# A change to a kernel

A Trainium2 kernel in raw Bass. Each change is traced through the code before it is run; then its result is given, and at the end why.

## The inputs

The reference program's inputs, by name, type and shape:

~~~text
x: float32 [6250, 256]
src: int32 [200000]
dst: int32 [200000]
L0_gnn_W: float32 [3, 256, 256]
L0_gnn_al: float32 [3, 8, 32]
L0_gnn_ar: float32 [3, 8, 32]
L0_gnn_b: float32 [3, 256]
L0_mix_Wq: float32 [256, 256]
L0_mix_Wkv: float32 [512, 256]
L0_mix_Wproj: float32 [256, 256]
L0_mix_bproj: float32 [256]
L0_ffn_gamma: float32 [256]
L0_ffn_beta: float32 [256]
L0_ffn_Wr: float32 [256, 8]
L0_ffn_br: float32 [8]
L0_ffn_W1: float32 [8, 256, 512]
L0_ffn_b1: float32 [8, 512]
L0_ffn_W2: float32 [8, 512, 256]
L0_ffn_b2: float32 [8, 256]
~~~

## The kernel

This version passes the check below. Parts that the changes do not touch are left out, as marked.

~~~python
import numpy as np
import concourse.bass as bass
from concourse import mybir
from contextlib import ExitStack
F32 = mybir.dt.float32
BF16 = mybir.dt.bfloat16
I32 = mybir.dt.int32
U32 = mybir.dt.uint32
ALU = mybir.AluOpType
ACT = mybir.ActivationFunctionType
AX = mybir.AxisListType
P = 128
N = 6250
E = 200000
C = 256
H = 8
D = C // H
LAYERS = 3
NT = -(-N // P)
NP = NT * P
CH = 4
SLOT = CH * P
RING = 4
CELL = 64
CELLS = -(-E // (CELL * P))
EP = CELLS * CELL * P
NO_NODE = 65536
BIG = 4096
EXT = C + 3 * H
MSG = H * (D + 1)
ROW = MSG + 2 * H
UV = 2 * H
EXPERTS = 8
HID = 512
HB = HID // P
# ... lines 36 to 42 stand in the diff
    2 * P + 3 * NT + 1 + 2 * CELLS, 2 * P + 3 * NT + 2 + 2 * CELLS, 3 * P + 3 * NT + 2 + 2 * CELLS,
    4 * P + 3 * NT + 2 + 2 * CELLS)
K_ALL = K_NODE + NT + 1
def constants():
    k = np.zeros((P, K_ALL), np.float32)
    p = np.arange(P)[:, None]
    k[:, K_ID:K_IOTA] = np.eye(P)
    k[:, K_IOTA:K_BASE] = np.arange(P)
# ... lines 51 to 61 left out
def build(nc, a, out):
    es = ExitStack()
    with es:
        def sb(name, shape, dt=F32):
            return es.enter_context(nc.sbuf_tensor(name, shape, dt))
        def sem(name):
            return es.enter_context(nc.semaphore(name))
# ... lines 69 to 73 left out
        ident, iota = kc[:, K_ID:K_IOTA], kc[:, K_IOTA:K_BASE]
        ones = kc[:, K_ONE:K_ONE + P]
        node = kc[:, K_NODE:K_ALL]
        base, valid = kc[:, K_BASE:K_VALID], kc[:, K_VALID:K_CELL]
# ... lines 78 to 84 left out
        w1 = sb("w1", [P, EXPERTS, 2, HID])
        w2 = sb("w2", [P, EXPERTS, HB, C])
        b1 = sb("b1", [P, EXPERTS * HB])
        b2 = sb("b2", [EXPERTS, C])
        wr = sb("wr", [P, 2, EXPERTS])
# ... lines 90 to 92 left out
        uv = sb("uv", [P, NT, UV])
        uvb = sb("uvb", [P, 3, NT + 1, UV], BF16)
        meta = sb("meta", [P, RING, CH, 2], I32)
        dstb = sb("dstb", [P, RING, SLOT], I32)
        gat = sb("gat", [P, RING, CH, ROW])
        dl = sb("dl", [P, CH])
        sel = sb("sel", [P, CH, P])
        selT = sb("selT", [P, CH, P], BF16)
        lg2 = sb("lg2", [P, CH, UV])
        lg = sb("lg", [P, CH, H])
        ex = sb("ex", [P, CH, H])
        msg = sb("msg", [P, CH, MSG])
        zb = sb("zb", [P, MSG], BF16)
        ctl = sb("ctl", [1, NT, 4], I32)
        small = sb("small", [P, 512])
        ismall = sb("ismall", [P, 64], I32)
# ... lines 109 to 114 left out
        xn = sb("xn", [P, 2, C])
        xT = sb("xT", [P, 2, 2, P])
        hrow = sb("hrow", [P, 2, ROW])
        rec = sb("rec", [P, H])
        region = sb("region", [P, 3456])
        dcell = region[:, 0:CELLS * CELL].bitcast(I32).rearrange("p (a b) -> p a b", b=CELL)
        albc = region[:, 1600:1600 + LAYERS * C].rearrange("p (l c) -> p l c", c=C)
# ... lines 122 to 127 stand in the diff
        vx = region[:, 1792:1792 + C + 1]
        ctxm = region[:, 2060:2316].rearrange("p (b n) -> p b n", b=2)
        ksx = region[:, 2316:2572].rearrange("p (b n) -> p b n", b=2)
        qTs = region[:, 2572:2828].rearrange("p (b n) -> p b n", b=2)
        den = region[:, 2828:3084]
        ats = region[:, 3084:3340]
# ... lines 134 to 140 stand in the diff
            return x.rearrange("p (h d) -> p h d", h=H)
        bank = [es.enter_context(nc.psum_tensor(f"bank{i}", [P, 512], F32)) for i in range(8)]
        acc = bank[0]
        uv_p = bank[2]
        tp = bank[3]
        hp = bank[4]
        x_in, k_in, w_in, d_in, late_in = map(sem, ("x_in", "k_in", "w_in", "d_in", "late_in"))
        ext_ready, var_ready, std_ready, flags_ready, flagsT_ready, slots_ready, sums_ready, ctl_ready = map(
            sem, ("ext_ready", "var_ready", "std_ready", "flags_ready", "flagsT_ready", "slots_ready", "sums_ready",
                  "ctl_ready"))
        ctl_out, ctl_in, zeros_ready = sem("ctl_out"), sem("ctl_in"), sem("zeros_ready")
        xn_ready, xn_free, xT_psum, xT_ready = map(sem, ("xn_ready", "xn_free", "xT_psum", "xT_ready"))
# ... lines 153 to 164 stand in the diff
                  "ctx_done", "ctx_ready"))
        qT_in, at_psum, ats_ready, o_psum, o_free = map(sem, ("qT_in", "at_psum", "ats_ready", "o_psum", "o_free"))
        f_var, f_std, f_var2, f_std2 = map(sem, ("f_var", "f_std", "f_var2", "f_std2"))
        f_xn, f_tp, f_xT, f_lg, f_d, f_t, f_w, f_wT_p, f_wT, f_b2, f_h, f_g, f_y, f_yd, f_acc = map(
            sem, ("f_xn", "f_tp", "f_xT", "f_lg", "f_d", "f_t", "f_w", "f_wT_p", "f_wT", "f_b2", "f_h", "f_g",
                  "f_y", "f_yd", "f_acc"))
        f_out = [sem("f_out0"), sem("f_out1")]
        ROWS = [[16 * (NT // 2 + 2), 16 * (NT // 2 + 1)]] + [[16 * (NT + 1), 0]] * (LAYERS - 1)
        LATE = 12
        FRONT, BACK = range(0, CH // 2), range(CH // 2, CH)
        block = es.enter_context(nc.Block())
        def tile_ctl(eng, T):
# ... lines 177 to 182 stand in the diff
        TOTAL_MAX = NT * SLOTS_MAX
        @block.sync
        def _(sp):
            sp.dma_start(dcell, a["dst"].rearrange("(p a b) -> p a b", p=P, b=CELL)).then_inc(d_in, 16)
            sp.dma_start(kc[:], a["consts"]).then_inc(k_in, 16)
            sp.dma_start(res[:], a["x"].rearrange("(t p) c -> p t c", p=P)).then_inc(x_in, 16)
            for l in range(LAYERS):
                sp.dma_start(wext[:, l, :, 0:C], a["W"][l].rearrange("(k p) c -> p k c", p=P)).then_inc(w_in, 16)
            sp.dma_start(albc, a["al"].rearrange("(a l) c -> a l c", a=1).to_broadcast([P, LAYERS, C])).then_inc(w_in, 16)
            sp.dma_start(arbc, a["ar"].rearrange("(a l) c -> a l c", a=1).to_broadcast([P, LAYERS, C])).then_inc(w_in, 16)
            for dst, src in ((b_bc[:], a["b"].rearrange("(a l) c -> a l c", a=1).to_broadcast([P, LAYERS, C])),
# ... lines 194 to 199 left out
                             (w2[:, :, :, :], a["W2"].rearrange("e (k p) c -> p e k c", p=P)),
                             (b1[:], a["b1"]), (b2[:], a["b2"]), (gb[:], a["gb"]),
                             (wr[:], a["Wr"].rearrange("(k p) c -> p k c", p=P))):
                sp.dma_start(dst, src).then_inc(late_in, 16)
            sp.wait_ge(ctl_ready, 1)
            sp.dma_start(ctl_d, ismall[0:NT, 4:8]).then_inc(ctl_out, 16)
            sp.wait_ge(ctl_out, 16)
            sp.dma_start(ctl[:], ctl_d.rearrange("(a t) c -> a t c", a=1)).then_inc(ctl_in, 16)
            sp.wait_ge(ctl_in, 16)
# ... lines 209 to 215 stand in the diff
                                 a["dst"][bass.ds(edge, SLOT)].rearrange("(a e) -> a e", a=1).to_broadcast([P, SLOT])
                                 ).then_inc(dst_in[l], 16)
# ... lines 218 to 223 stand in the diff
                    with sp.Fori(0, n_T) as k:
                        edge = nc.s_assert_within(start + k * SLOT, 0, EP - SLOT,
                                                  skip_runtime_bounds_check_because="a tile's slots end inside the padding")
                        load_slot(edge, before + k)
                rounds = sp.value_load(ctl[0:1, 0:1, 3:4].rearrange("a b c -> a (b c)"), min_val=12, max_val=TOTAL_MAX // RING)
                load_slot(0, rounds * RING + RING)
            for b in range(2):
                sp.sem_inc(f_out[b], 16)
            def store(T, b):
                sp.wait_ge(f_acc, T + 1)
                sp.dma_start(out[bass.ds(T * P, P), :], yacc[:, b, :]).then_inc(f_out[b], 16)
# ... lines 235 to 237 left out
                store(2 * i + 2, 0)
            for b in range(2):
                sp.wait_ge(f_out[b], ROWS[0][b])
        @block.gpsimd
        def _(pool):
            pool.memset(zb[:], 0.0).then_inc(zeros_ready, 1)
            pool.memset(hrow[:], 1.0).then_inc(zeros_ready, 1)
# ... lines 245 to 255 stand in the diff
                def announce(r, turn):
                    pool.wait_ge(slot_in[l][r], 16 * CH * turn)
                    pool.sem_inc(gathered[l], 1)
# ... lines 259 to 277 stand in the diff
        def _(act):
            def row_copy(T, b, l, turn):
                act.wait_ge(row_out[l][b], 16 * turn)
                act.wait_ge(h_done[l], T + 1)
                act.activation(by_head(hrow[:, b, 0:MSG])[:, :, 0:D], hp[:, 0:C].rearrange("p (h d) -> p h d", h=H), ACT.Copy)
                act.activation(hrow[:, b, MSG:ROW], hp[:, C:C + UV], ACT.Copy)
                act.activation(eler[:, bass.ds(T, 1), :].rearrange("p a c -> p (a c)"), hp[:, C:EXT], ACT.Copy).then_inc(hp_free[l], 1)
                act.drain()
                act.dma_start(table[l][bass.ds(T * P, P), :], hrow[:, b, :]).then_inc(row_out[l][b], 16)
            for b in range(2):
                act.sem_inc(row_out[0][b], 16)
                act.sem_inc(xT_out[b], 16)
            act.sem_inc(hp_free[0], 1)
# ... lines 291 to 293 left out
            def first(T, b, turn):
                act.wait_ge(xT_out[b], 16 * turn)
                act.wait_ge(xT_psum, T + 1)
                act.activation(xT[:, b, :, :].rearrange("p a b -> p (a b)"), tp[:, 0:C], ACT.Copy).then_inc(xT_ready, 1)
                act.wait_ge(xT_ready, T + 1)
                act.dma_start(xnT_d[bass.ds(T, 1), :, :].rearrange("a p c -> (a p) c"),
                              xT[:, b, :, :].rearrange("p a b -> p (a b)")).then_inc(xT_out[b], 16)
# ... lines 301 to 307 left out
            for l in range(LAYERS):
                if l + 1 < LAYERS:
                    act.sem_inc(row_out[l + 1][0], 16)
                    act.sem_inc(hp_free[l + 1], 1)
                if l == 0:
                    act.sem_inc(q_out, 16)
                act.wait_ge(ctl_in, 16)
                with act.Fori(0, NT) as T:
                    n_T, before = tile_ctl(act, T)
                    if l == 0:
                        act.dma_start(xnTs.rearrange("p b n -> p (b n)"),
                                      xnT_d[bass.ds(T, 1), :, :].rearrange("a p c -> (a p) c")).then_inc(xnT_in, 16)
                    if l == 1:
                        act.dma_start(qTs.rearrange("p b n -> p (b n)"),
                                      qT_d[bass.ds(T, 1), :, :].rearrange("a p c -> (a p) c")).then_inc(qT_in, 16)
# ... lines 323 to 329 stand in the diff
                        act.activation(vx[:, 0:C], bank[5][:, C:2 * C], ACT.Copy).then_inc(v_ready, 1)
                        act.wait_ge(neg_ready, T + 1)
                        act.activation(epos, neg, ACT.Exp).then_inc(exp_ready, 1)
                        act.wait_ge(kq_ready, T + 1)
                        act.dma_start(qT_d[bass.ds(T, 1), :, :].rearrange("a p c -> (a p) c"), kq[:, C:2 * C]).then_inc(q_out, 16)
                    if l + 1 < LAYERS:
                        act.wait_ge(xoT_psum[l], T + 1)
                        act.activation(xT[:, 0, :, :].rearrange("p a b -> p (a b)"), tp[:, 0:C], ACT.Copy).then_inc(xoT_ready[l], 1)
                        row_copy(T, 0, l + 1, T + 1)
                if l == 0:
                    act.wait_ge(q_out, 16 * (NT + 1))
            act.wait_ge(late_in, 16 * LATE)
            act.wait_ge(f_var, 1)
# ... lines 343 to 364 stand in the diff
            dve.wait_ge(w_in, 16 * (LAYERS + 2))
            hv = hit[:, 0:LAYERS * 2 * C].rearrange("p (l k c) -> p l k c", l=LAYERS, k=2)
            hr = hit[:, 0:LAYERS * 2 * C].rearrange("p (l h d) -> p l h d", l=LAYERS * 2, h=H)
            wflat = wext[:, :, :, :].rearrange("p l k c -> p (l k) c")
            for src, at in ((albc, C), (arbc, C + UV)):
                for l in range(LAYERS):
                    dve_v.tensor_tensor(hv[:, l], wext[:, l, :, 0:C], src[:, l:l + 1, :].to_broadcast([P, 2, C]), ALU.mult)
# ... lines 372 to 374 left out
            dve_v.tensor_scalar(wflat[:, :, C + H:C + UV], wflat[:, :, C:C + H], SLOPE, None, ALU.mult).then_inc(ext_ready, 1)
# ... lines 376 to 385 left out
            def res_tile(T):
                return res[:, bass.ds(T, 1), :].rearrange("p a c -> p (a c)")
# ... lines 388 to 390 left out
            dve_v.tensor_scalar(rstd[:], mv[:, :, 1], EPS, None, ALU.add).then_inc(var_ready, 1)
# ... lines 392 to 413 left out
            dve.sem_inc(flags_ready, 1)
# ... lines 415 to 434 left out
            dve_v.tensor_copy(lf[0:NT, 3:4], ismall[0:NT, 1:2]).then_inc(slots_ready, 1)
# ... lines 436 to 447 left out
            dve_v.tensor_tensor(ismall[0:NT, 5:6], lf[0:NT, 0:1], lf[0:NT, 3:4], ALU.add).then_inc(ctl_ready, 1)
            dve.wait_ge(std_ready, 1)
            dve_v.reciprocal(rstd[:], rstd[:])
            dve.drain()
            def first(T, b):
                dve.wait_ge(xn_free, T + 1)
                dve_v.tensor_scalar(xn[:, b, :], res_tile(T), mv[:, bass.ds(T, 1), 0:1].rearrange("p a b -> p (a b)"),
                                    rstd[:, bass.ds(T, 1)], ALU.subtract, ALU.mult).then_inc(xn_ready, 1)
            first(0, 0)
# ... lines 457 to 462 stand in the diff
                dve_v.tensor_reduce(small[:, H:2 * H], ext[:, 0:H, :], AX.X, ALU.min)
# ... lines 464 to 483 stand in the diff
                c = hit[:, 0:NT * H].rearrange("p (t h) -> p t h", h=H)
                dve_v.tensor_tensor(c, u, v, ALU.max)
                dve.drain()
                dve_v.tensor_tensor(u, er, c, ALU.subtract)
                dve_v.tensor_scalar(v, er, SLOPE, None, ALU.mult)
                dve.drain()
                dve_v.tensor_tensor(v, v, c, ALU.subtract)
                dve.drain()
                flat = uv[:, :, :].rearrange("p t c -> p (t c)")
                rest = hit[:, 1024:1024 + NT * UV]
                part = [uvb[:, i, 0:NT, :].rearrange("p t c -> p (t c)") for i in range(3)]
                dve_v.tensor_copy(part[0], flat)
                dve.drain()
                dve_v.tensor_tensor(rest, flat, part[0], ALU.subtract)
                dve.drain()
                dve_v.tensor_copy(part[1], rest)
# ... lines 500 to 506 stand in the diff
                reference_logits(l)
                dve.drain()
                dve.sem_inc(slot_free[l], RING - 1)
                dve.sem_inc(acc_free[l], 1)
                dve.wait_ge(ctl_in, 16)
                if l == 1:
                    dve.sem_inc(o_free, 1)
# ... lines 514 to 516 left out
                def selectT(n, T):
                    dve.wait_ge(meta_ready[l], n + 1)
                    dve_v.tensor_scalar(selT[:, :, :], dstb[:, bass.ds(n % RING, 1), :].rearrange("p a (e c) -> p (a c) e", c=CH),
                                        node[:, bass.ds(T, 1)], None, ALU.is_equal).then_inc(selT_ready[l], 1)
                def place(n, T):
                    dve.wait_ge(meta_ready[l], n + 1)
                    if not isinstance(n, int):
                        dve.wait_ge(sel_ready[l], CH * n)
                    dve_v.tensor_scalar(dl[:], meta[:, bass.ds(n % RING, 1), :, 1:2].rearrange("p a c w -> p (a c w)"),
                                        base[:, bass.ds(T, 1)], None, ALU.subtract).then_inc(slot_free[l], 1)
                    dve.drain()
                def select(n, chunks):
                    for c in chunks:
                        if not isinstance(n, int):
                            dve.wait_ge(agg_done[l], CH * n + c + 1)
                        dve_v.tensor_scalar(sel[:, c, :], iota, dl[:, c:c + 1], None, ALU.is_equal).then_inc(sel_ready[l], 1)
# ... lines 533 to 535 left out
                dve.sem_inc(agg_done[l], CH)
                with dve.Fori(0, NT) as T:
                    n_T, before = tile_ctl(dve, T)
                    with dve.Fori(0, n_T) as k:
                        n = before + k
                        rows = gat[:, bass.ds(n % RING, 1), :, :].rearrange("p a c w -> p (a c) w")
                        dve.wait_ge(uv_ready[l], n + 1)
                        dve.wait_ge(gathered[l], n + 1)
# ... lines 544 to 546 left out
                        dve_v.tensor_tensor(lg[:], lg2[:, :, 0:H], lg2[:, :, H:UV], ALU.max).then_inc(logit_ready[l], 1)
                        selectT(n + 1, next_tile(T, k, n_T))
                        select(n, BACK)
                        dve.wait_ge(ex_ready[l], n + 1)
                        for c in range(CH):
                            last = dve_v.tensor_tensor(
                                by_head(msg[:, c, :]), by_head(rows[:, c, 0:MSG]),
                                ex[:, c, :].unsqueeze(2).to_broadcast([P, H, D + 1]), ALU.mult).then_inc(msg_ready[l], 1)
# ... lines 555 to 576 left out
                    if l == 0:
# ... lines 578 to 582 left out
                        dve_v.scalar_tensor_tensor(kq[:, C:2 * C], tp[:, C:2 * C], 0.0, epos[:, C:2 * C], ALU.max, ALU.add).then_inc(kq_ready, 1)
                    if l == 1:
# ... lines 585 to 589 left out
                        dve_v.tensor_tensor(ats, bank[5][:, 0:C], den, ALU.mult).then_inc(ats_ready, 1)
                        dve.wait_ge(o_psum, T + 1)
                        dve_v.tensor_tensor(res_tile(T), res_tile(T), bank[6][:, 0:C], ALU.add).then_inc(o_free, 1)
                if l == 0:
# ... lines 594 to 599 left out
                    dve.sem_inc(ctx_ready, 1)
# ... lines 601 to 603 left out
            dve.sem_inc(f_var, 1)
# ... lines 605 to 607 left out
            with dve.Fori(0, NT // 7) as i:
# ... lines 609 to 615 left out
                dve.drain()
                for j in range(7):
                    dve_v.bn_aggr(bag[:, j, :], bst[:, j, :])
                dve.drain()
                dve_v.tensor_copy(mv2[:, bass.ds(7 * i, 7), :], bag[:])
                dve.drain()
            dve_v.tensor_scalar(rstd2[:], mv2[:, :, 1], EPS, None, ALU.add).then_inc(f_var2, 1)
# ... lines 623 to 647 stand in the diff
                dve.drain()
                dve_v.tensor_scalar(wf, iota[:, 0:EXPERTS], i8[:, 0:1], w12[:, 0:1], ALU.is_equal, ALU.mult)
# ... lines 650 to 670 stand in the diff
            pe.wait_ge(flags_ready, 1)
            fl = small[:, 128:128 + 2 * NT].rearrange("p (w t) -> p w t", w=2)
            pe.matmul(tp[0:NT, 0:P], fl[:, 0, :], ident, start=True, stop=True)
            pe.matmul(tp[0:NT, P:2 * P], fl[:, 1, :], ident, start=True, stop=True).then_inc(flagsT_ready, 1)
            pe.wait_ge(slots_ready, 1)
            n_f = small[0:NT, 243:244]
            pe.matmul(tp[0:NT, 256:257], kc[0:NT, K_TRI:K_TRI + NT], n_f, start=True, stop=True)
            pe.matmul(tp[0:NT, 257:258], ones[0:NT, 0:NT], n_f, start=True, stop=True).then_inc(sums_ready, 1)
# ... lines 679 to 681 left out
            pe.sem_inc(xn_free, 2)
            def project(T, l, b, s_before=None):
                pe.wait_ge(hp_free[l], T + 1)
                for k in range(2):
                    last = pe.matmul(hp[:, 0:EXT], xT[:, b, k, :], wext[:, l, k, :], start=(k == 0), stop=(k == 1))
                    if k == 0 and s_before is not None:
                        last.then_inc(s_before, 1)
                last.then_inc(h_done[l], 1)
            def turn_tile(src, s_done):
                pe.transpose(tp[:, 0:P], src[:, 0:P], ident)
                pe.transpose(tp[:, P:2 * P], src[:, P:C], ident).then_inc(s_done, 1)
# ... lines 693 to 697 left out
            pe.wait_ge(xn_ready, 1)
            turn_tile(xn[:, 0, :], xT_psum)
            with pe.Fori(0, NT // 2) as i:
                first(2 * i, 0)
                first(2 * i + 1, 1)
            pe.wait_ge(xT_ready, NT)
            project(NT - 1, 0, 0)
# ... lines 705 to 714 stand in the diff
                        for part in range(3):
                            last = pe.matmul(uv_p[:, c * UV:(c + 1) * UV], selT[:, c, :],
# ... lines 717 to 723 stand in the diff
                    for b in range(2):
                        zeros(bank[6 + b][:, 0:C + 1], True, False)
                prepare(0, 0)
                with pe.Fori(0, NT) as T:
                    n_T, before = tile_ctl(pe, T)
                    pe.wait_ge(acc_free[l], T + 1)
                    zeros(acc[:, 0:MSG], True, False)
                    with pe.Fori(0, n_T) as k:
                        n = before + k
                        prepare(n + 1, next_tile(T, k, n_T))
                        for c in range(CH):
                            pe.wait_ge(sel_ready[l], CH * n + c + 1)
                            pe.wait_ge(msg_ready[l], CH * n + c + 1)
                            pe.matmul(acc[:, 0:MSG], sel[:, c, :], msg[:, c, :], start=False, stop=False).then_inc(agg_done[l], 1)
                    zeros(acc[:, 0:MSG], False, True).then_inc(acc_done[l], 1)
                    if l == 0:
# ... lines 740 to 742 left out
                        for o in range(2):
                            for c in range(2):
                                last = pe.matmul(tp[:, C + o * P:C + (o + 1) * P], wqT[:, c, o * P:(o + 1) * P], xnTs[:, c, :],
                                                 start=(c == 0), stop=(c == 1))
                        last.then_inc(mix_psum, 1)
                    if l == 1:
                        pe.wait_ge(ctx_ready, 1)
                        pe.wait_ge(qT_in, 16 * (T + 1))
                        for b in range(2):
                            pe.matmul(bank[5][:, b * P:(b + 1) * P], ctxm[:, b, :], qTs[:, b, :], start=True, stop=True)
                            last = pe.matmul(bank[5][:, C + b * P:C + (b + 1) * P], ksx[:, b, :], qTs[:, b, :], start=True, stop=True)
                        last.then_inc(at_psum, 1)
                    if l == 0:
                        pe.wait_ge(kq_ready, T + 1)
                        pe.wait_ge(v_ready, T + 1)
                        for b in range(2):
                            last = pe.matmul(bank[6 + b][:, 0:C + 1], kq[:, b * P:(b + 1) * P], vx, start=False, stop=False)
                        last.then_inc(mix_free, 1)
                    if l + 1 < LAYERS:
                        pe.wait_ge(xo_ready[l], T + 1)
                        turn_tile(xn[:, 0, :], xoT_psum[l])
                        pe.wait_ge(xoT_ready[l], T + 1)
                        project(T, l + 1, 0)
                    if l == 1:
                        pe.wait_ge(ats_ready, T + 1)
                        pe.wait_ge(o_free, T + 1)
                        for b in range(2):
                            last = pe.matmul(bank[6][:, 0:C], ats[:, b * P:(b + 1) * P], wpT[:, b, :], start=(b == 0), stop=(b == 1))
                        last.then_inc(o_psum, 1)
# ... lines 772 to 808 stand in the diff
    v = {n: np.asarray(x) for n, x in inputs.items()}
    edges = np.zeros((EP, 2), np.int32)
    edges[:, 1] = NO_NODE
    edges[:E, 0] = v["src"]
    edges[:E, 1] = v["dst"]
    x = np.zeros((NP, C), np.float32)
    x[:N] = v["x"]
# ... lines 816 to 833 left out
~~~

## The check

Each version is built for the chip and then run in the instruction-level simulator with its race detector on. The run must end, and the outputs must be finite and agree with the reference within bounds. A version can fail by a data race, a semaphore race, a deadlock, NaN or inf, wrong values, a read of memory that it has not written, or a refusal by the build. The simulator fills memory that was never written with NaN and refuses most reads of bytes that still belong to an earlier tile.

## Change 1, to the kernel above

~~~diff
--- before.py
+++ after.py
@@ -36,7 +36,8 @@
 SLOPE = 0.2
 LEAK = 0.01
 EPS = 1e-5
-SAFE = 60.0
+R_LOGIT, R_MAX, R_INDEX, R_D, R_T, R_W12, R_W = 0, 8, 16, 24, 28, 32, 40
+SAFE = -1.0
 LOW = -1e30
 K_ID, K_IOTA, K_BASE, K_VALID, K_CELL, K_CINV, K_TRI, K_LAST, K_MASK, K_ONE, K_NODE = (
     0, P, 2 * P, 2 * P + NT + 1, 2 * P + 2 * NT + 1, 2 * P + 2 * NT + 1 + CELLS, 2 * P + 2 * NT + 1 + 2 * CELLS,
@@ -122,6 +123,8 @@
         arbc = region[:, 2400:2400 + LAYERS * C].rearrange("p (l c) -> p l c", c=C)
         hit = gat[:, :, :, :].rearrange("p a b c -> p (a b c)")
         xnTs = region[:, 0:256].rearrange("p (b n) -> p b n", b=2)
+        spanflag = ismall[0:1, 8:9]
+        seg = msg[:, :, :].rearrange("p c m -> p (c m)")[:, 0:H * P].rearrange("p (h n) -> p h n", h=H)
         neg = region[:, 256:768]
         epos = region[:, 768:1280]
         kq = region[:, 1280:1792]
@@ -134,7 +137,7 @@
         zt = region[:, 0:7 * C].rearrange("p (j c) -> p j c", j=7)
         gT = region[:, 0:1024].rearrange("p (s b n) -> p s b n", s=2, b=HB)
         yacc = region[:, 1024:1536].rearrange("p (s c) -> p s c", s=2)
-        rt = region[:, 1536:1700]
+        rt = region[:, 1536:1664].rearrange("p (s c) -> p s c", s=2)
         wT = region[0:EXPERTS, 1700:1828]
         mi8 = region[:, 1830:1838].bitcast(U32)
         def by_head(x):
@@ -153,12 +156,16 @@
         xT_out = [sem("xT_out0"), sem("xT_out1")]
         h_done, hp_free = ([sem(f"{n}{l}") for l in range(LAYERS)] for n in ("h_done", "hp_free"))
         row_out = [[sem(f"row_out{l}_{b}") for b in range(2)] for l in range(LAYERS)]
-        (uvb_ready, extremes, extremesT, spread, spread_done, meta_in, dst_in, slot_taken, meta_ready, gathered, slot_free, sel_ready, selT_ready, uv_ready, logit_ready, ex_ready, msg_ready, agg_done, acc_done, acc_free, xo_ready, xoT_psum,
-         xoT_ready) = (
+        (meta_in, dst_in, meta_ready, gathered, slot_free, sel_ready, selT_ready, uv_ready, logit_ready, ex_ready, msg_ready, agg_done, acc_done, acc_free) = (
             [sem(f"{n}{l}") for l in range(LAYERS)] for n in (
-                "uvb_ready", "extremes", "extremesT", "spread", "spread_done", "meta_in", "dst_in", "slot_taken", "meta_ready", "gathered", "slot_free",
+                "meta_in", "dst_in", "meta_ready", "gathered", "slot_free",
                 "sel_ready", "selT_ready", "uv_ready", "logit_ready", "ex_ready", "msg_ready",
-                "agg_done", "acc_done", "acc_free", "xo_ready", "xoT_psum", "xoT_ready"))
+                "agg_done", "acc_done", "acc_free"))
+        xo_ready, xoT_psum, xoT_ready = ([sem(f"{n}{l}") for l in range(LAYERS - 1)] for n in ("xo_ready", "xoT_psum", "xoT_ready"))
+        seg_free, seg_meta, seg_rows, seg_max, seg_turned = (
+            [sem(f"{n}{l}") for l in range(LAYERS)] for n in ("seg_free", "seg_meta", "seg_rows", "seg_max", "seg_turned"))
+        extremes, extremesT, spread, spread_done, span_ready, uvb_ready, slot_taken, seg_taken = map(
+            sem, ("extremes", "extremesT", "spread", "spread_done", "span_ready", "uvb_ready", "slot_taken", "seg_taken"))
         slot_in = [[sem(f"slot_in{l}_{r}") for r in range(RING)] for l in range(LAYERS)]
         xnT_in, mix_psum, neg_ready, exp_ready, v_ready, kq_ready, mix_free, q_out, ctx_done, ctx_ready = map(
             sem, ("xnT_in", "mix_psum", "neg_ready", "exp_ready", "v_ready", "kq_ready", "mix_free", "q_out",
@@ -177,6 +184,9 @@
             n = eng.value_load(ctl[0:1, bass.ds(T, 1), 1:2].rearrange("a b c -> a (b c)"), min_val=1, max_val=SLOTS_MAX)
             before = eng.value_load(ctl[0:1, bass.ds(T, 1), 2:3].rearrange("a b c -> a (b c)"), min_val=0, max_val=TOTAL_MAX)
             return n, before
+        def exact_tiles(eng, l):
+            eng.wait_ge(span_ready, l + 1)
+            return eng.value_load(spanflag, min_val=0, max_val=NT)
         def next_tile(T, k, n):
             return nc.s_assert_within(T + (k + 1) // n, 0, NT, skip_runtime_bounds_check_because="k < n")
         SLOTS_MAX = EP // SLOT + RING
@@ -209,7 +219,7 @@
             for l in range(LAYERS):
                 def load_slot(edge, n):
                     sp.wait_ge(slot_free[l], n + 1)
-                    sp.sem_inc(slot_taken[l], 1)
+                    sp.sem_inc(slot_taken, 1)
                     sp.dma_start(meta[:, bass.ds(n % RING, 1), :, :].rearrange("p a c w -> p (a c w)"),
                                  a["edges"][bass.ds(2 * edge, SLOT * 2)].rearrange("(p f) -> p f", p=P)).then_inc(meta_in[l], 16)
                     sp.dma_start(dstb[:, bass.ds(n % RING, 1), :].rearrange("p a e -> p (a e)"),
@@ -218,6 +228,16 @@
                     sp.wait_ge(meta_in[l], 16 * (n + 1))
                     sp.wait_ge(dst_in[l], 16 * (n + 1))
                     sp.sem_inc(meta_ready[l], 1)
+                with sp.Fori(0, exact_tiles(sp, l)) as T:
+                    n_T, before = tile_ctl(sp, T)
+                    start = sp.value_load(ctl[0:1, bass.ds(T, 1), 0:1].rearrange("a b c -> a (b c)"), min_val=0, max_val=EP)
+                    with sp.Fori(0, n_T) as k:
+                        edge = nc.s_assert_within(start + k * SLOT, 0, EP - SLOT,
+                                                  skip_runtime_bounds_check_because="a tile's slots end inside the padding")
+                        sp.wait_ge(seg_free[l], before + k + 1)
+                        sp.sem_inc(seg_taken, 1)
+                        sp.dma_start(meta[:, 0, :, :].rearrange("p c w -> p (c w)"),
+                                     a["edges"][bass.ds(2 * edge, SLOT * 2)].rearrange("(p f) -> p f", p=P)).then_inc(seg_meta[l], 16)
                 with sp.Fori(0, NT) as T:
                     n_T, before = tile_ctl(sp, T)
                     start = sp.value_load(ctl[0:1, bass.ds(T, 1), 0:1].rearrange("a b c -> a (b c)"), min_val=0, max_val=EP)
@@ -245,11 +265,11 @@
             pool.wait_ge(ctl_in, 16)
             rounds = pool.value_load(ctl[0:1, 0:1, 3:4].rearrange("a b c -> a (b c)"), min_val=12, max_val=TOTAL_MAX // RING)
             for l in range(LAYERS):
-                def gather(n, r):
+                def gather_rows(r, s_done):
                     for c in range(CH):
                         pool.indirect_dma_start(gat[:, r, c, :], None, table[l],
                                                 bass.IndirectOffsetOnAxis(meta[:, r, c, 0:1].bitcast(U32), 0)
-                                                ).then_inc(slot_in[l][r], 16)
+                                                ).then_inc(s_done, 16)
                 def ready(n):
                     pool.wait_ge(slot_free[l], n + 1)
                     pool.wait_ge(meta_ready[l], n + 1)
@@ -259,19 +279,25 @@
                 for b in range(2):
                     if ROWS[l][b]:
                         pool.wait_ge(row_out[l][b], ROWS[l][b])
+                with pool.Fori(0, exact_tiles(pool, l)) as T:
+                    n_T, before = tile_ctl(pool, T)
+                    with pool.Fori(0, n_T) as k:
+                        pool.wait_ge(seg_meta[l], 16 * (before + k + 1))
+                        pool.sem_inc(seg_taken, 1)
+                        gather_rows(0, seg_rows[l])
                 for n in range(2):
                     ready(n)
-                    gather(n, n)
+                    gather_rows(n, slot_in[l][n])
                 with pool.Fori(0, rounds) as i:
                     for j in range(RING):
                         n = RING * i + 2 + j
                         ready(n)
                         announce(j, i + 1)
-                        gather(n, (2 + j) % RING)
+                        gather_rows((2 + j) % RING, slot_in[l][(2 + j) % RING])
                 for j in range(2):
                     ready(RING * rounds + 2 + j)
                     announce(j, rounds + 1)
-                    gather(RING * rounds + 2 + j, 2 + j)
+                    gather_rows(2 + j, slot_in[l][2 + j])
                 for j in range(2, RING):
                     announce(j, rounds + 1)
         @block.scalar
@@ -323,7 +349,9 @@
                     with act.Fori(0, n_T) as k:
                         n = before + k
                         act.wait_ge(logit_ready[l], n + 1)
-                        act.activation(ex[:], lg[:], ACT.Exp).then_inc(ex_ready[l], 1)
+                        act.activation(ex[:], lg[:], ACT.Relu, scale=-1.0)
+                        act.drain()
+                        act.activation(ex[:], ex[:], ACT.Exp, scale=-1.0).then_inc(ex_ready[l], 1)
                     if l == 0:
                         act.wait_ge(mix_psum, T + 1)
                         act.wait_ge(mix_free, T + 1)
@@ -343,22 +371,39 @@
             act.activation(rstd[:], rstd[:], ACT.Sqrt).then_inc(f_std, 1)
             act.wait_ge(f_var2, 1)
             act.activation(rstd2[:], rstd2[:], ACT.Sqrt).then_inc(f_std2, 1)
-            with act.Fori(0, NT) as T:
+            def gelu(T, e):
+                act.wait_ge(f_h, EXPERTS * T + e + 1)
+                for k in range(HB):
+                    last = act.activation(gT[:, e % 2, k, :], bank[5 + e % 2][:, k * P:(k + 1) * P], ACT.Gelu,
+                                          bias=b1[:, e * HB + k:e * HB + k + 1])
+                last.then_inc(f_g, 1)
+            def to_features(T, b):
                 act.wait_ge(f_tp, T + 1)
                 for c in range(2):
-                    act.activation(xT[:, 0, c, :], tp[:, c * P:(c + 1) * P], ACT.Identity,
+                    act.activation(xT[:, b, c, :], tp[:, c * P:(c + 1) * P], ACT.Identity,
                                    bias=gb[:, 2 + c:3 + c], scale=gb[:, c:c + 1]).then_inc(f_xT, 1)
+            def router_tanh(T, b):
                 act.wait_ge(f_d, T + 1)
-                act.activation(rt[:, 40:41], rt[:, 24:25], ACT.Tanh, scale=0.5).then_inc(f_t, 1)
+                act.activation(rt[:, b, R_T:R_T + 1], rt[:, b, R_D:R_D + 1], ACT.Tanh, scale=0.5).then_inc(f_t, 1)
+            def weights_copy(T):
+                act.wait_ge(f_wT_p, T + 1)
+                act.activation(wT, bank[7][0:EXPERTS, 0:P], ACT.Copy).then_inc(f_wT, 1)
+            def expert_tile(T, b, following):
                 for e in range(EXPERTS):
-                    if e == 1:
-                        act.wait_ge(f_wT_p, T + 1)
-                        act.activation(wT, hp[0:EXPERTS, 128:256], ACT.Copy).then_inc(f_wT, 1)
-                    act.wait_ge(f_h, EXPERTS * T + e + 1)
-                    for k in range(HB):
-                        last = act.activation(gT[:, e % 2, k, :], bank[5 + e % 2][:, k * P:(k + 1) * P], ACT.Gelu,
-                                              bias=b1[:, e * HB + k:e * HB + k + 1])
-                    last.then_inc(f_g, 1)
+                    gelu(T, e)
+                    if following and e == 2:
+                        to_features(T + 1, 1 - b)
+                    if following and e == 5:
+                        router_tanh(T + 1, 1 - b)
+                    if following and e == 6:
+                        weights_copy(T + 1)
+            to_features(0, 0)
+            router_tanh(0, 0)
+            weights_copy(0)
+            with act.Fori(0, NT // 2) as i:
+                expert_tile(2 * i, 0, True)
+                expert_tile(2 * i + 1, 1, True)
+            expert_tile(NT - 1, 0, False)
         @block.vector
         def _(dve):
             dve_v = nc.vector
@@ -457,6 +502,33 @@
             with dve.Fori(0, NT // 2) as i:
                 first(2 * i + 1, 1)
                 first(2 * i + 2, 0)
+            def exact_maxima(l):
+                dve.sem_inc(seg_free[l], 1)
+                with dve.Fori(0, exact_tiles(dve, l)) as T:
+                    n_T, before = tile_ctl(dve, T)
+                    dve_v.memset(seg, LOW)
+                    with dve.Fori(0, n_T) as k:
+                        dve.wait_ge(seg_rows[l], 16 * CH * (before + k + 1))
+                        dve_v.tensor_scalar(dl[:], meta[:, 0, :, 1:2].rearrange("p c w -> p (c w)"),
+                                            base[:, bass.ds(T, 1)], None, ALU.subtract)
+                        dve.drain()
+                        for c in range(CH):
+                            dve_v.tensor_scalar(sel[:, c, :], iota, dl[:, c:c + 1], LOW, ALU.not_equal, ALU.mult)
+                        dve.drain()
+                        for c in range(CH):
+                            for h in range(H):
+                                dve_v.scalar_tensor_tensor(seg[:, h, :], sel[:, c, :], gat[:, 0, c, MSG + h:MSG + h + 1],
+                                                           seg[:, h, :], ALU.add, ALU.max)
+                            dve.drain()
+                        dve.sem_inc(seg_free[l], 1)
+                    dve.sem_inc(seg_max[l], 1)
+                    dve.wait_ge(seg_turned[l], T + 1)
+                    for b in range(2):
+                        dve_v.tensor_reduce(small[:, 96 + b * H // 2:96 + (b + 1) * H // 2],
+                                            bank[6 + b][:, :].rearrange("p (h e) -> p h e", h=H // 2), AX.X, ALU.max)
+                    dve.drain()
+                    dve_v.tensor_copy(uv[:, bass.ds(T, 1), 0:H].rearrange("p a h -> p (a h)"), small[:, 96:96 + H])
+                    dve.drain()
             def reference_logits(l):
                 ext = eler[:, :, :].rearrange("p t c -> p c t")
                 dve_v.tensor_reduce(small[:, 0:H], ext[:, 0:H, :], AX.X, ALU.max)
@@ -464,20 +536,27 @@
                 dve.drain()
                 dve_v.tensor_scalar(small[:, H:2 * H], small[:, H:2 * H], -1.0, None, ALU.mult)
                 dve.drain()
-                dve.sem_inc(extremes[l], 1)
-                dve.wait_ge(extremesT[l], 1)
+                dve.sem_inc(extremes, 1)
+                dve.wait_ge(extremesT, l + 1)
                 dve_v.tensor_reduce(small[0:2 * H, 16:17], tp[0:2 * H, 0:P], AX.X, ALU.max)
                 dve.drain()
                 dve_v.tensor_scalar(small[0:2 * H, 32:48], ident[0:2 * H, 0:2 * H], small[0:2 * H, 16:17], None, ALU.mult)
                 dve.drain()
-                dve.sem_inc(spread[l], 1)
-                dve.wait_ge(spread_done[l], 1)
+                dve.sem_inc(spread, 1)
+                dve.wait_ge(spread_done, l + 1)
                 dve_v.tensor_copy(small[:, 64:80], tp[:, 0:2 * H])
                 dve.drain()
+                dve_v.tensor_tensor(small[:, 80:80 + H], small[:, 64:64 + H], small[:, 64 + H:80], ALU.add)
+                dve_v.tensor_copy(uv[:, :, 0:H], small[:, 64:64 + H].unsqueeze(1).to_broadcast([P, NT, H]))
+                dve.drain()
+                dve_v.tensor_reduce(small[:, 88:89], small[:, 80:80 + H], AX.X, ALU.max)
+                dve.drain()
+                dve_v.tensor_scalar(spanflag, small[0:1, 88:89], SAFE, float(NT), ALU.is_gt, ALU.mult).then_inc(span_ready, 1)
+                exact_maxima(l)
                 er = eler[:, :, 2 * H:3 * H]
                 u, v = uv[:, :, 0:H], uv[:, :, H:UV]
                 hb = [P, NT, H]
-                dve_v.tensor_tensor(u, er, small[:, 64:64 + H].unsqueeze(1).to_broadcast(hb), ALU.add)
+                dve_v.tensor_tensor(u, u, er, ALU.add)
                 dve.drain()
                 dve_v.tensor_scalar(v, u, SLOPE, None, ALU.mult)
                 dve.drain()
@@ -500,7 +579,7 @@
                 dve.drain()
                 dve_v.tensor_tensor(rest, rest, part[1], ALU.subtract)
                 dve.drain()
-                dve_v.tensor_copy(part[2], rest).then_inc(uvb_ready[l], 1)
+                dve_v.tensor_copy(part[2], rest).then_inc(uvb_ready, 1)
             dve_v.memset(uvb[:, :, NT, :], 0.0)
             for l in range(LAYERS):
                 dve.wait_ge(hp_free[l], NT + 1)
@@ -623,25 +702,27 @@
             dve.wait_ge(f_std2, 1)
             dve_v.reciprocal(rstd2[:], rstd2[:])
             dve.drain()
-            def expert_tile(T, b, turn):
-                z = xn[:, 0, :]
+            def normalise(T, b):
+                z = xn[:, b, :]
                 dve_v.tensor_scalar(z, res_tile(T), mv[:, bass.ds(T, 1), 0:1].rearrange("p a b -> p (a b)"),
                                     rstd[:, bass.ds(T, 1)], ALU.subtract, ALU.mult)
                 dve.drain()
                 dve_v.tensor_scalar(z, z, mv2[:, bass.ds(T, 1), 0:1].rearrange("p a b -> p (a b)"),
                                     rstd2[:, bass.ds(T, 1)], ALU.subtract, ALU.mult).then_inc(f_xn, 1)
-                lgt, mx, i8, d, t, w12, wf = (rt[:, 0:8], rt[:, 8:16], rt[:, 16:24], rt[:, 24:25], rt[:, 40:41],
-                                              rt[:, 42:44], rt[:, 48:56])
-                tmp = rt[:, 56:64]
+            def largest_two(T, b):
+                lgt, mx, i8 = (rt[:, b, at:at + 8] for at in (R_LOGIT, R_MAX, R_INDEX))
                 dve.wait_ge(f_lg, T + 1)
                 dve_v.tensor_tensor(lgt, hp[:, 0:EXPERTS], br[:], ALU.add)
                 dve.drain()
                 dve_v.max(mx, lgt)
                 dve.drain()
                 dve_v.max_index(mi8, mx, lgt)
-                dve_v.tensor_tensor(d, mx[:, 0:1], mx[:, 1:2], ALU.subtract).then_inc(f_d, 1)
+                dve_v.tensor_tensor(rt[:, b, R_D:R_D + 1], mx[:, 0:1], mx[:, 1:2], ALU.subtract).then_inc(f_d, 1)
                 dve.drain()
                 dve_v.tensor_copy(i8, mi8)
+            def weights(T, b):
+                i8, t, w12 = rt[:, b, R_INDEX:R_INDEX + 8], rt[:, b, R_T:R_T + 1], rt[:, b, R_W12:R_W12 + 2]
+                wf, tmp = rt[:, b, R_W:R_W + EXPERTS], rt[:, b, R_LOGIT:R_LOGIT + EXPERTS]
                 dve.wait_ge(f_t, T + 1)
                 dve_v.tensor_scalar(w12[:, 0:1], t, 0.5, 0.5, ALU.mult, ALU.add)
                 dve_v.tensor_scalar(w12[:, 1:2], t, -0.5, 0.5, ALU.mult, ALU.add)
@@ -650,21 +731,32 @@
                 dve_v.tensor_scalar(tmp, iota[:, 0:EXPERTS], i8[:, 1:2], w12[:, 1:2], ALU.is_equal, ALU.mult)
                 dve.drain()
                 dve_v.tensor_tensor(wf, wf, tmp, ALU.add).then_inc(f_w, 1)
+            def expert_tile(T, b, turn, following):
+                if following:
+                    dve.wait_ge(f_tp, T + 1)
+                    normalise(T + 1, 1 - b)
                 dve.wait_ge(f_out[b], 16 * turn)
                 dve.wait_ge(f_b2, T + 1)
-                dve_v.tensor_tensor(yacc[:, b, :], res_tile(T), hp[:, 256:512], ALU.add)
+                dve_v.tensor_tensor(yacc[:, b, :], res_tile(T), bank[2][:, 0:C], ALU.add)
                 dve.drain()
                 for e in range(EXPERTS):
                     dve.wait_ge(f_y, EXPERTS * T + e + 1)
-                    last = dve_v.scalar_tensor_tensor(yacc[:, b, :], bank[e % 2][:, 0:C], wf[:, e:e + 1],
-                                                      yacc[:, b, :], ALU.mult, ALU.add).then_inc(f_yd, 1)
-                    dve.drain()
+                    dve_v.scalar_tensor_tensor(yacc[:, b, :], bank[e % 2][:, 0:C], rt[:, b, R_W + e:R_W + e + 1],
+                                               yacc[:, b, :], ALU.mult, ALU.add).then_inc(f_yd, 1)
+                    dve.drain()
+                    if following and e == 3:
+                        largest_two(T + 1, 1 - b)
+                    if following and e == 4:
+                        weights(T + 1, 1 - b)
                 dve.sem_inc(f_acc, 1)
             dve.sem_inc(f_yd, 2)
-            expert_tile(0, 0, 1)
+            normalise(0, 0)
+            largest_two(0, 0)
+            weights(0, 0)
             with dve.Fori(0, NT // 2) as i:
-                expert_tile(2 * i + 1, 1, i + 1)
-                expert_tile(2 * i + 2, 0, i + 2)
+                expert_tile(2 * i, 0, i + 1, True)
+                expert_tile(2 * i + 1, 1, i + 1, True)
+            expert_tile(NT - 1, 0, NT // 2 + 1, False)
         @block.tensor
         def _(pe):
             pe.wait_ge(k_in, 16)
@@ -705,10 +797,10 @@
             def zeros(dst, start, stop):
                 return pe.matmul(dst, zb[:, 0:P], zb[:, 0:dst.shape[1]], start=start, stop=stop)
             for l in range(LAYERS):
-                pe.wait_ge(extremes[l], 1)
-                pe.matmul(tp[0:2 * H, 0:P], small[:, 0:2 * H], ident, start=True, stop=True).then_inc(extremesT[l], 1)
-                pe.wait_ge(spread[l], 1)
-                pe.matmul(tp[:, 0:2 * H], ones[0:2 * H, :], small[0:2 * H, 32:48], start=True, stop=True).then_inc(spread_done[l], 1)
+                pe.wait_ge(extremes, l + 1)
+                pe.matmul(tp[0:2 * H, 0:P], small[:, 0:2 * H], ident, start=True, stop=True).then_inc(extremesT, 1)
+                pe.wait_ge(spread, l + 1)
+                pe.matmul(tp[:, 0:2 * H], ones[0:2 * H, :], small[0:2 * H, 32:48], start=True, stop=True).then_inc(spread_done, 1)
                 def prepare(n, T):
                     pe.wait_ge(selT_ready[l], n + 1)
                     for c in range(CH):
@@ -717,7 +809,12 @@
                                              uvb[:, part, bass.ds(T, 1), :].rearrange("p a b -> p (a b)"),
                                              start=(part == 0), stop=(part == 2))
                     last.then_inc(uv_ready[l], 1)
-                pe.wait_ge(uvb_ready[l], 1)
+                with pe.Fori(0, exact_tiles(pe, l)) as T:
+                    pe.wait_ge(seg_max[l], T + 1)
+                    for h in range(H):
+                        last = pe.transpose(bank[6 + h // 4][:, (h % 4) * P:(h % 4 + 1) * P], seg[:, h, :], ident)
+                    last.then_inc(seg_turned[l], 1)
+                pe.wait_ge(uvb_ready, l + 1)
                 if l == 0:
                     pe.wait_ge(late_in, 16 * LATE)
                     pe.sem_inc(mix_free, 1)
@@ -772,37 +869,56 @@
                 if l == 0:
                     zeros(bank[6][:, 0:C + 1], False, True)
                     zeros(bank[7][:, 0:C + 1], False, True).then_inc(ctx_done, 1)
-            with pe.Fori(0, NT) as T:
+            def turn_next(T, b):
                 pe.wait_ge(f_xn, T + 1)
-                turn_tile(xn[:, 0, :], f_tp)
+                turn_tile(xn[:, b, :], f_tp)
+            def route(T, b):
                 pe.wait_ge(f_xT, 2 * (T + 1))
                 for c in range(2):
-                    last = pe.matmul(hp[:, 0:EXPERTS], xT[:, 0, c, :], wr[:, c, :], start=(c == 0), stop=(c == 1))
+                    last = pe.matmul(hp[:, 0:EXPERTS], xT[:, b, c, :], wr[:, c, :], start=(c == 0), stop=(c == 1))
                 last.then_inc(f_lg, 1)
-                def up(e):
-                    for k in range(HB):
-                        for c in range(2):
-                            last = pe.matmul(bank[5 + e % 2][:, k * P:(k + 1) * P], w1[:, e, c, k * P:(k + 1) * P],
-                                             xT[:, 0, c, :], start=(c == 0), stop=(c == 1))
-                    last.then_inc(f_h, 1)
-                def down(e):
-                    pe.wait_ge(f_g, EXPERTS * T + e + 1)
-                    pe.wait_ge(f_yd, EXPERTS * T + e + 1)
-                    for k in range(HB):
-                        last = pe.matmul(bank[e % 2][:, 0:C], gT[:, e % 2, k, :], w2[:, e, k, :],
-                                         start=(k == 0), stop=(k == HB - 1))
-                    last.then_inc(f_y, 1)
-                up(0)
-                up(1)
+            def turn_weights(T, b):
                 pe.wait_ge(f_w, T + 1)
-                pe.matmul(hp[0:EXPERTS, P:2 * P], rt[:, 48:48 + EXPERTS], ident, start=True, stop=True).then_inc(f_wT_p, 1)
-                down(0)
+                pe.matmul(bank[7][0:EXPERTS, 0:P], rt[:, b, R_W:R_W + EXPERTS], ident, start=True, stop=True).then_inc(f_wT_p, 1)
+            def down_bias(T):
                 pe.wait_ge(f_wT, T + 1)
-                pe.matmul(hp[:, C:2 * C], wT, b2[:], start=True, stop=True).then_inc(f_b2, 1)
-                for e in range(2, EXPERTS):
-                    up(e)
-                    down(e - 1)
-                down(EXPERTS - 1)
+                pe.matmul(bank[2][:, 0:C], wT, b2[:], start=True, stop=True).then_inc(f_b2, 1)
+            def up(b, e):
+                for k in range(HB):
+                    for c in range(2):
+                        last = pe.matmul(bank[5 + e % 2][:, k * P:(k + 1) * P], w1[:, e, c, k * P:(k + 1) * P],
+                                         xT[:, b, c, :], start=(c == 0), stop=(c == 1))
+                last.then_inc(f_h, 1)
+            def down(T, e):
+                pe.wait_ge(f_g, EXPERTS * T + e + 1)
+                pe.wait_ge(f_yd, EXPERTS * T + e + 1)
+                for k in range(HB):
+                    last = pe.matmul(bank[e % 2][:, 0:C], gT[:, e % 2, k, :], w2[:, e, k, :],
+                                     start=(k == 0), stop=(k == HB - 1))
+                last.then_inc(f_y, 1)
+            def expert_tile(T, b, following):
+                for e in range(EXPERTS):
+                    if e + 1 < EXPERTS:
+                        up(b, e + 1)
+                    elif following:
+                        down_bias(T + 1)
+                        up(1 - b, 0)
+                    down(T, e)
+                    if following and e == 1:
+                        turn_next(T + 1, 1 - b)
+                    if following and e == 3:
+                        route(T + 1, 1 - b)
+                    if following and e == 5:
+                        turn_weights(T + 1, 1 - b)
+            turn_next(0, 0)
+            route(0, 0)
+            up(0, 0)
+            turn_weights(0, 0)
+            down_bias(0)
+            with pe.Fori(0, NT // 2) as i:
+                expert_tile(2 * i, 0, True)
+                expert_tile(2 * i + 1, 1, True)
+            expert_tile(NT - 1, 0, False)
 def kernel(**inputs):
     import concourse.bacc as bacc
     from concourse.bass_utils import run_bass_kernel_spmd
~~~

### Trace

1. The hunks, in order.
   - Constants: `SAFE` goes from 60.0 to -1.0, and `R_*` offsets are added.
   - Views: `spanflag = ismall[0:1, 8:9]`; `seg` lies over `msg`; `rt` becomes `[P, 2, 64]` at 1536:1664.
   - Semaphores: several per-layer ones become single and are waited with `l + 1`; `seg_*`, `span_ready` and `seg_taken` are new.
   - SP and Pool: a pre-pass loads `meta[:, 0]` and gathers `gat[:, 0]`.
   - ACT: `Exp` becomes Relu, drain, Exp. The expert phase is pipelined over tiles on ACT, DVE and PE, with banks 2 and 7 taking the bias and the weight transpose.
   - DVE: `exact_maxima`; `reference_logits` writes `uv` and `spanflag`.
   - PE: transposes of `seg` into banks 6 and 7.

2. Flag. The columns 64:72 and 72:80 of `small` hold max and -min of the source logit, so their sum is at least 0. `is_gt` against -1.0 gives 1, times 49, so the pre-pass runs for all 49 tiles in each layer. SP, Pool, DVE and PE all wait `span_ready >= l + 1`, and its increment rides on the writing instruction. The write for layer l+1 follows DVE's waits on work that each reader did after its load. This closes.

3. Does the single slot-0 buffer stay ordered? `seg_free` starts at 1, so slot 0 passes. Slot m needs m+1, supplied after DVE drains slot m-1. Pool waits `16 * (m + 1)` on `seg_meta`; four gathers add 64; DVE waits `64 * (m + 1)`. Only one slot is in flight, so partial DMA counts cannot mix. The last slot is consumed before `slot_free` receives its 3, so `load_slot(0, 0)` cannot overwrite early. The previous layer's gathers are `announce`d and waited by DVE before the flag is raised.

4. `seg` takes 8 × 128 = 1024 of the 4 × 264 = 1056 columns of `msg`. The preceding layer's PE reads of `msg` and `sel` end before `acc_done`. `memset` for T+1 follows `seg_turned >= T + 1`, and PE's next transpose follows a later `seg_max`, raised after DVE read banks 6 and 7. Each bank takes 4 × 128 fp32 = 2 KiB; the Trainium skill's PSUM page gives one bank that size. Layer 0's `zeros` on banks 6 and 7 follow `uvb_ready`. Closed.

5. Values. A matching node column gets 0 + el, others about -1e30. The running max, the transpose and a reduction over the edges give the node's maximum. `MSG + h` is el, since `hrow[:, b, MSG:ROW]` copies `hp[:, C:C + UV]`. A node with no edges gets u near -1e30, c near -2e29, and the three bf16 parts stay finite; selection multiplies them by 0. ACT computes exp(-relu(-lg)) = exp(min(lg, 0)), with a drain between.

6. Does DVE read `ctl` too early? `exact_maxima` calls `tile_ctl(dve, T)` inside `reference_logits(l)`, while the printed `dve.wait_ge(ctl_in, 16)` comes after that call. In layer 0 DVE's direct edges before the read are `hp_free`, `extremesT` and `spread_done`. The last two come from PE, which also needs `ctl`. PE's printed loop has no `ctl_in` wait of its own, though `selT_ready` would cover its first `tile_ctl`. Lines 679 to 681, PE waits or setup before `xn_free`, are left out. A `ctl_in` wait there would order the DVE read through `extremesT`; without one the read is unordered against SP's DMA. By then DVE has gone through 49 tiles, so stale data is improbable; the exposure is to the race detector. This stays open.

7. Pipelined expert phase, tile 0.
   - PE prologue: `turn_next(0)`, `route(0)`, `up(0, 0)`, `turn_weights(0)`, `down_bias(0)`.
   - ACT prologue: features, tanh, `weights_copy(0)`. DVE prologue: normalise, `largest_two`, `weights`. The chain f_xn, f_tp, f_xT, f_lg, f_d, f_t, f_w, f_wT_p, f_wT, f_b2 runs without a cycle.

8. A middle tile T. DVE normalises T+1 at the start, waiting `f_tp >= T + 1`, already met. PE turns it after `down(T, 1)`; ACT copies it after gelu 2; PE routes after `down(T, 3)`. DVE takes the top two after adding expert 3. PE's `down(T, 5)` needs `f_yd >= 8T + 6`, that is 8T+4 additions beyond the initial 2; expert 3 supplies that before `largest_two`. ACT's tanh follows gelu 5, which needs only `up(b, 5)`. DVE's `weights` follows expert 4, PE transposes after `down(T, 5)`, and ACT copies after gelu 6. `down_bias(T + 1)` then finds `f_wT` at T+2. No cycle appears.

9. Reuse in that pipeline. `up(e + 1)` overwrites the bank of `e - 1` after `down(T, e - 1)` waited its gelu. `gT[e % 2]` is rewritten after `up(e)`, which PE issues behind `down(e - 2)`; the TensorE page states that matmuls complete in program order. Bank 2 is rewritten at e = 7 after `down(T, 6)` required 8T+5 additions, hence after DVE read it. Bank 7 is rewritten only after the previous `f_wT`. `xT[:, 1 - b]` is rewritten after `f_h` of a later tile. Closed.

10. `rt` columns: `R_W + 8` = 48 of 64, and 1664 lies below `wT` at 1700. `tmp` reuses the logits after `max_index` and drains. `i8` is read behind the drain in `weights`.

11. Last trip: 24 pairs plus tile 48. Its DVE wait on `f_out[0]` is 16 × 25; 16 initial plus 24 earlier stores gives 400. SP's final 16 × 26 is met.

12. Semaphores: 69 per-layer ones become 42 + 6 + 15 + 8 = 71, two more. `seg_taken` has increments from two engines but no printed wait.

13. Weighing. The protocols, the pipeline and the numbers close. The one open place is DVE's early `tile_ctl` in layer 0, a possible data race decided by PE's unprinted waits. Since every printed engine that reads `ctl` before any covering edge waits explicitly, the printed lines do not establish a fault; an order through `extremesT` would close it. A narrow pass is forecast, with a data race as the alternative.

Verdict before the run: it passes the check (chance of passing: 56 in 100).

### Result

The version failed with a data race.

~~~text
RaceCondition: Single-core race (core 0)
READ(ctl) without proper synchronization with prior op WRITE(ctl) that updates ctl_in to 16, but this READ only waited on ctl_in >= 0. The prior op is SDMA packets on HWDGE queue of SP (qSPDynamicHW) engines 0 (#21 on engine 0).
Prior Instruction I-75 :  SP DMACopy wait:S[ctl_out]>=16 out=[dt.int32@ctl_set:[[196, 1], [1, 196]]] in=[dt.int32@ctl_d_set:[[196, 1], [1, 196]]] queue=qSPDynamicHW mode=Copy oob_is_err=True cce_op=AluOpType.bypass single_packet=False ant_dge_precooked=True  update:S[ctl_in]+=16
Current Instruction I-2222 : DVE TensorLoad out=[R[DVE_tmp_load_ctl_2213]] in=[dt.int32@ctl_set:R[DVE_tmp_2220][[196, 1], [1, 1]], dt.int32@ctl_set:R[DVE_tpb_base_hi][[196, 1], [1, 1]]] 
~~~

## Trying a fix

Step 6 left this open. `I-2222` is the DVE load of `ctl` for `tile_ctl(dve, T)` in `exact_maxima`, with `ctl_in` known only as >= 0; `I-75` is SP's DMA that raises it by 16. The added `exact_maxima(l)` call precedes DVE's wait, which this repair puts before `reference_logits(l)`.

~~~diff
--- before.py
+++ after.py
@@ -584,9 +584,9 @@
             for l in range(LAYERS):
                 dve.wait_ge(hp_free[l], NT + 1)
+                dve.wait_ge(ctl_in, 16)
                 reference_logits(l)
                 dve.drain()
                 dve.sem_inc(slot_free[l], RING - 1)
                 dve.sem_inc(acc_free[l], 1)
-                dve.wait_ge(ctl_in, 16)
                 if l == 1:
                     dve.sem_inc(o_free, 1)
~~~

The moved wait precedes every `ctl` read in DVE's layer loop, and SP supplies `ctl_in` from `ctl_ready`, which DVE raised earlier, so no cycle arises. No count changes. PE's pre-pass reads only the flag, and its later `tile_ctl` follows `selT_ready`, sent behind the moved wait. The run stopped before most of the pre-pass and the expert pipeline, so a hidden race or wrong value there is the main risk. Chance of passing: 74 in 100.

The patched version passed the check.

The run confirms that a DVE wait ahead of `reference_logits(l)` orders the `ctl` reads and that no second fault shows in this check; the patched version was not run on a chip. The patch cures the fault and keeps the whole change. It gives up only a possible overlap in layer 0, of the logit extremes with SP's `ctl` transfers. SP, ACT and Pool have printed `ctl_in` waits, and PE's `tile_ctl` follows `selT_ready`, so no other printed place needs mending. The wait need not stand before the whole of `reference_logits(l)`: inside that routine, ahead of the first `tile_ctl(dve, T)`, it would order the same read.

## Why change 1 failed

Before the change, the same DVE wait stood ahead of DVE's tile loop and protected `tile_ctl` there. The change added a `tile_ctl` in `exact_maxima`, which runs ahead of that wait, so in layer 0 it reads `ctl` with nothing that orders it after SP's DMA. A semaphore that DVE raises itself, such as `span_ready`, says nothing about SP's DMA.

The rule comes from the message and from the Trainium skill's DMA page, where landed data is known only from the full semaphore count. No wait enforces the order on a chip either, and a stale `ctl` would give wrong loop counts. The failing version was not run on a chip, and DVE does 49 tiles of other work first, so whether the read would be stale there is unclear.

The trace in hindsight. Step 6 found the place but left it open by supposing a `ctl_in` wait on PE that no printed line shows, passed on through `extremesT`.

Step 13 then said that every printed engine reading `ctl` before a covering edge waits explicitly. That is false of DVE itself, whose wait came after the read, as step 6 had just set down.

The printed edges pointed to the race, and only a wait in the lines left out could have closed it. `hp_free[0]` likely reaches DVE from ACT work placed before ACT's own `act.wait_ge(ctl_in, 16)`, though part of that work is left out. `extremesT` and `spread_done` come from PE, with no `ctl_in` wait in its printed lines.

Step 6 rightly kept its remark that stale data is improbable apart from the race report, since the detector judges order, not time.

The other counts recheck: 71 semaphores against 69, and 400 on `f_out[0]`. The patched version passed with them unchanged.

To carry over. When a change moves an engine's read of DMA-written data into a routine called earlier, check that the read is still ordered after the DMA's full completion count, by this engine's own wait or by a semaphore from an engine that has waited for it. A semaphore the engine raises itself is no substitute.
